# A change to a kernel

A Trainium2 kernel in Tile for eight cores. Each change is traced through the code before it is run; then its result is given, and at the end why.

## The inputs

From the reference program:

~~~python
kernel_name = 'mk_decoder_postln_d1_seqx_r8_719112'
~~~

The reference program's inputs, by name, type and shape, before any split over the cores:

~~~text
x: bfloat16 [32, 64, 128]
ctx_768: bfloat16 [32, 64, 96]
L0_attn_key_param_tokens: bfloat16 [512, 128]
L0_attn_value_param_tokens: bfloat16 [512, 128]
L0_xattn_Wq: bfloat16 [128, 1024]
L0_xattn_Wk: bfloat16 [96, 1024]
L0_xattn_Wv: bfloat16 [96, 1024]
L0_xattn_Wo: bfloat16 [1024, 128]
L0_xattn_bo: bfloat16 [128]
L0_ffn_W1: bfloat16 [8, 128, 512]
L0_ffn_b1: bfloat16 [8, 512]
L0_ffn_W2: bfloat16 [8, 512, 128]
L0_ffn_b2: bfloat16 [8, 128]
L0_ffn_Wr: bfloat16 [128, 8]
L0_ffn_br: bfloat16 [8]
~~~

## The kernel

This version passes the check below. Lines that stand in the diff are not repeated here, as marked.

~~~python
import concourse.bass as bass
import concourse.tile as tile
from concourse import mybir
from concourse.masks import make_identity
BF = mybir.dt.bfloat16
F32 = mybir.dt.float32
ACT = mybir.ActivationFunctionType
ALU = mybir.AluOpType
AX = mybir.AxisListType
NT = 2
def input_shard_spec():
    return {
# ... lines 13 to 18 stand in the diff
    out = outs[0]
    x_d = ins["x"].rearrange("b s d -> (b s) d")
# ... lines 21 to 34 stand in the diff
        ctx_sb = cst.tile([128, NT, 96], BF, name="ctx_sb")
        wk_sb = cst.tile([96, 1024], BF, name="wk_sb")
        wv_sb = cst.tile([96, 8, 2, 64], BF, name="wv_sb")
        wq_sb = cst.tile([128, 1024], BF, name="wq_sb")
        wo_sb = cst.tile([128, 8, 128], BF, name="wo_sb")
        bo_sb = cst.tile([128, 128], BF, name="bo_sb")
        w1_sb = cst.tile([128, 8, 128, 4], BF, name="w1_sb")
        w2_sb = cst.tile([128, 8, 4, 128], BF, name="w2_sb")
        b1_sb = cst.tile([128, 128, 4], BF, name="b1_sb")
# ... lines 44 to 52 stand in the diff
        act.dma_start(wk_sb[:], ins["L0_xattn_Wk"][:, :])
        sp.dma_start(wq_sb[:], ins["L0_xattn_Wq"][:, :])
        act.dma_start(v_sb[:], ins["L0_attn_value_param_tokens"].rearrange("(p c) d -> p c d", c=4))
        sp.dma_start(wv_sb[:], ins["L0_xattn_Wv"].rearrange("c (g a d) -> c g a d", a=2, d=64))
# ... lines 57 to 63 stand in the diff
        sp.dma_start(w1_sb[:, 4:8], w1_d[:, 4:8])
        sp.dma_start(b1_sb[0:8], ins["L0_ffn_b1"].rearrange("e (p c) -> e p c", c=4))
# ... lines 66 to 347 stand in the diff
~~~

## The check

Each version is built for the chip and then run in the instruction-level simulator with its race detector on. The run must end, and the outputs must be finite and agree with the reference within bounds. A version can fail by a data race, a semaphore race, a deadlock, NaN or inf, wrong values, a read of memory that it has not written, or a refusal by the build. The simulator fills memory that was never written with NaN and refuses most reads of bytes that still belong to an earlier tile. Tile gives a tile its slot at its first write; tiles of one tag take their slots in the order in which the code first writes them, while other ready work may be reordered; a deadlock over slots is found when the kernel is built. The race detector takes semaphore waits and drains, with what follows from them, as order. Queue order serves between TensorE's matmuls and transposes, except in the row-tile case below; on another engine it does not order a compute instruction's write after an earlier compute instruction's read, whatever the distance. It also counts as data races, when nothing orders them, two engines on one PSUM bank and 32-partition quadrant, reads included; two matmuls from different row tiles of one tiling mode into one bank and quadrant; and two Pool instructions in which different Q7 cores both read or both write the same 16 partitions, the cores being counted from each operand's start partition. A wait on an engine's compute instruction covers its earlier compute instructions. Most reads of SBUF or PSUM bytes last written under another tensor's name are refused, padding included.

## Change 1, to the kernel above

~~~diff
--- before.py
+++ after.py
@@ -13,6 +13,87 @@
         "x": (("core_a", "core_b", "hbm"), None, None),
         "ctx_768": (("core_a", "core_b", "hbm"), None, None),
     }
+NB = 8
+LAT = {"PE": 0.20, "DVE": 0.15, "ACT": 0.17, "POOL": 0.10}
+class Plan:
+    def __init__(self):
+        self.ops = {}
+    def op(self, name, cost, deps, fn, ps=(), ready=0.0, boost=0.0):
+        assert name not in self.ops, name
+        for d in deps:
+            assert d in self.ops, (name, d)
+        self.ops[name] = dict(name=name, cost=cost, deps=list(deps), fn=fn, ps=list(ps), ready=ready, boost=boost)
+    def order(self):
+        ops = self.ops
+        path = {}
+        succ = {n: [] for n in ops}
+        for n, o in ops.items():
+            for d in o["deps"]:
+                succ[d].append(n)
+        for n in reversed(list(ops)):
+            o = ops[n]
+            e, c = min(o["cost"].items(), key=lambda kv: kv[1])
+            path[n] = c + max([LAT[e] + path[s] for s in succ[n]], default=0.0) + o["boost"]
+        users = {}
+        for n, o in ops.items():
+            for p in o["ps"]:
+                users.setdefault(p, set()).add(n)
+        free = {e: 0.0 for e in LAT}
+        done, out = {}, []
+        banks = [0.0] * NB
+        held = {}
+        left = list(ops)
+        while left:
+            best = None
+            avail = min((b for i, b in enumerate(banks) if b is not None), default=None)
+            nfree = sum(b is not None for b in banks)
+            for n in left:
+                o = ops[n]
+                if any(d not in done for d in o["deps"]):
+                    continue
+                new = [p for p in o["ps"] if p not in held]
+                if len(new) > nfree:
+                    continue
+                r = max([done[d][0] + LAT[done[d][1]] for d in o["deps"]], default=0.0)
+                r = max(r, o["ready"])
+                if new:
+                    r = max(r, sorted(b for b in banks if b is not None)[len(new) - 1])
+                for e, c in o["cost"].items():
+                    st = max(r, free[e])
+                    key = (st + (c if len(o["cost"]) > 1 else 0.0) * 0.0, -path[n], c)
+                    if best is None or key < best[0]:
+                        best = (key, n, e, c, st, new)
+            assert best is not None, left
+            _, n, e, c, st, new = best
+            for m in left:
+                o = ops[m]
+                if m == n or e not in o["cost"] or path[m] <= path[n] or any(d not in done for d in o["deps"]):
+                    continue
+                nw = [p for p in o["ps"] if p not in held]
+                if len(nw) > nfree:
+                    continue
+                r = max([done[d][0] + LAT[done[d][1]] for d in o["deps"]] + [o["ready"], free[e]])
+                if nw:
+                    r = max(r, sorted(b for b in banks if b is not None)[len(nw) - 1])
+                if r < st + 0.5 * c and len(o["cost"]) == 1:
+                    n, c, st, new = m, o["cost"][e], r, nw
+            o = ops[n]
+            got = {}
+            for p in new:
+                i = min((i for i in range(NB) if banks[i] is not None), key=lambda i: banks[i])
+                banks[i] = None
+                held[p] = i
+                got[p] = i
+            free[e] = st + c
+            done[n] = (st + c, e)
+            left.remove(n)
+            for p in o["ps"]:
+                users[p].discard(n)
+                if not users[p]:
+                    banks[held[p]] = st + c + LAT[e]
+            out.append((st, n, e, got))
+        self.done = done
+        return out
 def kernel(tc: tile.TileContext, ins: dict, outs: list) -> None:
     nc = tc.nc
     pe, dve, act, pool, sp = nc.tensor, nc.vector, nc.scalar, nc.gpsimd, nc.sync
@@ -21,14 +102,9 @@
     ctx_d = ins["ctx_768"].rearrange("b s d -> (b s) d")
     with (
         tc.sbuf_pool(name="cst", bufs=1) as cst,
-        tc.sbuf_pool(name="wk", bufs=2) as wk,
-        tc.psum_pool(name="pbig", bufs=3) as pbig,
-        tc.psum_pool(name="psm", bufs=2) as psm,
+        tc.sbuf_pool(name="wk", bufs=1) as wk,
+        tc.psum_pool(name="psp", bufs=1) as psp,
     ):
-        def big(name):
-            return pbig.tile([128, 2, 512], F32, tag="big", name=name)
-        def small(name, dtype=F32):
-            return psm.tile([128, 512 if dtype == F32 else 1024], dtype, tag="sm", name=name)
         x_sb = cst.tile([128, NT, 128], BF, name="x_sb")
         k_sb = cst.tile([128, 4, 128], BF, name="k_sb")
         v_sb = cst.tile([128, 4, 128], BF, name="v_sb")
@@ -44,9 +120,6 @@
         b2_sb = cst.tile([128, 128], BF, name="b2_sb")
         wr_sb = cst.tile([128, 8], BF, name="wr_sb")
         br_sb = cst.tile([128, 8], BF, name="br_sb")
-        pool.memset(b1_sb[:], 0.0)
-        pool.memset(b2_sb[:], 0.0)
-        pool.memset(br_sb[:], 0.0)
         sp.dma_start(x_sb[:], x_d.rearrange("(t p) d -> p t d", p=128))
         act.dma_start(k_sb[:], ins["L0_attn_key_param_tokens"].rearrange("(p c) d -> p c d", c=4))
         sp.dma_start(ctx_sb[:], ctx_d.rearrange("(t p) d -> p t d", p=128))
@@ -57,7 +130,7 @@
         sp.dma_start(wo_sb[:], ins["L0_xattn_Wo"].rearrange("(g p) d -> p g d", p=128))
         sp.dma_start(bo_sb[:], ins["L0_xattn_bo"][:].partition_broadcast(128))
         sp.dma_start(wr_sb[:], ins["L0_ffn_Wr"][:, :])
-        sp.dma_start(br_sb[0:1, :], ins["L0_ffn_br"][:].unsqueeze(0))
+        sp.dma_start(br_sb[:], ins["L0_ffn_br"][:].partition_broadcast(128))
         w1_d = ins["L0_ffn_W1"].rearrange("e d (p c) -> d e p c", c=4)
         w2_d = ins["L0_ffn_W2"].rearrange("e (p c) d -> p e c d", c=4)
         sp.dma_start(w1_sb[:, 0:4], w1_d[:, 0:4])
@@ -66,282 +139,350 @@
         sp.dma_start(b2_sb[0:8, :], ins["L0_ffn_b2"][:, :])
         sp.dma_start(w2_sb[:, 0:4], w2_d[:, 0:4])
         sp.dma_start(w2_sb[:, 4:8], w2_d[:, 4:8])
+        warm = cst.tile([128, 512], BF, name="warm")
+        dve.memset(warm[:], 0.0)
         ident = cst.tile([128, 128], BF, name="ident")
         make_identity(nc, ident[:])
-        eall = cst.tile([128, 16, 64], BF, name="eall")
-        pool.tensor_copy(eall[:], ident[:, 0:16].unsqueeze(2).broadcast_to([128, 16, 64]))
-        onescol = cst.tile([128, 1], BF, name="onescol")
-        dve.memset(onescol[:], 1.0)
-        onesrow = cst.tile([128, 128], BF, name="onesrow")
-        dve.memset(onesrow[:], 1.0)
         hsum = cst.tile([128, 2], BF, name="hsum")
         dve.memset(hsum[:], 0.0)
         dve.memset(hsum[0:64, 0:1], 1.0)
         dve.memset(hsum[64:128, 1:2], 1.0)
         mhalf = cst.tile([128, 2], F32, name="mhalf")
         dve.memset(mhalf[:], -0.5)
+        eall = cst.tile([128, 16, 64], BF, name="eall")
+        pool.tensor_copy(eall[:], ident[:, 0:16].unsqueeze(2).broadcast_to([128, 16, 64]))
         nmax = [cst.tile([128, 128], BF, name=f"nmax{t}") for t in range(NT)]
         mpad = [cst.tile([128, 128], BF, name=f"mpad{t}") for t in range(NT)]
         for t in range(NT):
-            pool.memset(nmax[t][:], 0.0)
-            pool.memset(mpad[t][:], 0.0)
-        act.preload_act_table(ACT.Gelu)
-        xT = cst.tile([128, 256], BF, name="xT")
-        kT = cst.tile([128, 4, 128], BF, name="kT")
-        ps = small("xT_ps", BF)
-        for t in range(NT):
-            pe.transpose(ps[:, t * 128:(t + 1) * 128], x_sb[:, t, :], ident[:])
-        dve.tensor_copy(xT[:], ps[:, 0:256])
-        ps = small("kT_ps", BF)
-        for c in range(4):
-            pe.transpose(ps[:, c * 128:(c + 1) * 128], k_sb[:, c, :], ident[:])
-        dve.tensor_copy(kT[:].rearrange("p c s -> p (c s)"), ps[:, 0:512])
-        sc = big("sc_ps")
-        g = cst.tile([128, 4, 256], BF, name="g")
-        g2 = cst.tile([128, 4, 256], BF, name="g2")
-        for n in range(2):
-            for i in range(2):
-                pe.matmul(sc[:, n, i * 256:(i + 1) * 256], kT[:, 2 * n + i, :], xT[:], start=True, stop=True)
-            gn = g[:, 2 * n:2 * n + 2, :].rearrange("p c t -> p (c t)")
-            act.activation(gn, sc[:, n, :], ACT.Gelu)
-            dve.tensor_tensor(g2[:, 2 * n:2 * n + 2, :].rearrange("p c t -> p (c t)"), gn, gn, ALU.mult)
-        ctxT = cst.tile([96, 256], BF, name="ctxT")
-        ps = small("ctxT_ps", BF)
-        for t in range(NT):
-            pe.transpose(ps[0:96, t * 128:(t + 1) * 128], ctx_sb[:, t, :], ident[:])
-        dve.tensor_copy(ctxT[:], ps[0:96, 0:256])
-        keyT = cst.tile([128, 8, 256], BF, name="keyT")
-        for q in range(2):
-            p2 = big("keyT_ps")
-            for i in range(4):
-                j = 4 * q + i
-                pe.matmul(p2[:, i // 2, (i % 2) * 256:(i % 2) * 256 + 256], wk_sb[:, j * 128:(j + 1) * 128], ctxT[:], start=True, stop=True)
-            for i in range(2):
-                dst = keyT[:, 4 * q + 2 * i:4 * q + 2 * i + 2, :].rearrange("p c t -> p (c t)")
-                if i == 0:
-                    dve.tensor_copy(dst, p2[:, i, :])
-                else:
-                    act.copy(dst, p2[:, i, :])
-        wqT = cst.tile([128, 8, 128], BF, name="wqT")
-        ps = small("wqT_ps", BF)
-        for j in range(8):
-            pe.transpose(ps[:, j * 128:(j + 1) * 128], wq_sb[:, j * 128:(j + 1) * 128], ident[:])
-        dve.tensor_scalar(wqT[:].rearrange("p c d -> p (c d)"), ps[:], 0.125, None, ALU.mult)
-        kq = cst.tile([128, 4, 16, 64], BF, name="kq")
-        for q in range(4):
-            p2 = big("kq_ps")
-            for i in range(2):
-                for a in range(2):
-                    j = 2 * q + i
-                    r = slice(64 * a, 64 * a + 64)
-                    pe.matmul(p2[:, a, i * 256:(i + 1) * 256], wqT[r, j, :], keyT[r, j, :], start=True, stop=True)
-            for a in range(2):
-                src = p2[:, a, :].rearrange("p (g b k) -> p g b k", g=2, b=4)
-                dst = kq[:, :, 4 * q + a:4 * q + a + 3:2, :].rearrange("p b g k -> p g b k")
-                if a == 0:
+            dve.memset(nmax[t][:], 0.0)
+            dve.memset(mpad[t][:], 0.0)
+        dve.memset(b1_sb[:], 0.0)
+        dve.memset(b2_sb[:], 0.0)
+        pl = Plan()
+        op = pl.op
+        P = {}
+        BFP = set()
+        W = 0.43e-3
+        def PE(c):
+            return {"PE": c}
+        def V(c):
+            return {"DVE": c}
+        def A(c):
+            return {"ACT": c}
+        def G(c):
+            return {"POOL": c}
+        def EV(cols, bf=False):
+            return {"DVE": 0.065 + cols * (0.52e-3 if bf else 1.04e-3), "ACT": 0.05 + cols * 0.835e-3}
+        def copy(e, dst, src, scale=None):
+            if e == "DVE":
+                if scale is None:
                     dve.tensor_copy(dst, src)
                 else:
-                    act.copy(dst, src)
-        v2 = cst.tile([128, 4, 512], BF, name="v2")
-        for b2 in range(2):
-            p2 = big("v2_ps")
-            for i in range(2):
-                b = 2 * b2 + i
+                    dve.tensor_scalar(dst, src, scale, None, ALU.mult)
+            elif scale is None:
+                act.copy(dst, src)
+            else:
+                act.activation(dst, src, ACT.Copy, scale=scale)
+        def sb(name, shape, dtype=F32):
+            return wk.tile([128] + shape, dtype, tag=name, name=name)
+        xT = [sb(f"xT{t}", [128], BF) for t in range(NT)]
+        kT = sb("kT", [4, 128], BF)
+        ctxT = cst.tile([96, 256], BF, name="ctxT")
+        g = [sb(f"g{t}", [4, 128], BF) for t in range(NT)]
+        wqT = [sb(f"wqT{n}", [4, 128], BF) for n in range(2)]
+        keyT = [[sb(f"keyT{t}{n}", [4, 128], BF) for n in range(2)] for t in range(NT)]
+        kq = [[sb(f"kq{t}{n}", [2, 8, 64], BF) for n in range(2)] for t in range(NT)]
+        v2 = [[sb(f"v2{t}{b}", [512], BF) for b in range(2)] for t in range(NT)]
+        def f_warm(e):
+            for _ in range(5):
+                pe.matmul(P["warm"][:, 0:512], warm[:, 0:128], warm[:, 0:512], start=True, stop=True)
+        op("warm", PE(1.2), [], f_warm, ps=["warm"], ready=0.7)
+        op("tabg", A(1.283), [], lambda e: act.preload_act_table(ACT.Gelu), ready=1.5)
+        for t in range(NT):
+            BFP.add(f"xTp{t}")
+            op(f"xTp{t}", PE(0.11), ["warm"], lambda e, t=t: pe.transpose(P[f"xTp{t}"][:, 0:128], x_sb[:, t, :], ident[:]), ps=[f"xTp{t}"], ready=2.4)
+            op(f"xTc{t}", V(0.14), [f"xTp{t}"], lambda e, t=t: copy(e, xT[t][:], P[f"xTp{t}"][:, 0:128]), ps=[f"xTp{t}"])
+        BFP.add("kTp")
+        def f(e):
+            for c in range(4):
+                pe.transpose(P["kTp"][:, c * 128:(c + 1) * 128], k_sb[:, c, :], ident[:])
+        op("kTp", PE(0.43), ["warm"], f, ps=["kTp"], ready=2.9)
+        op("kTc", V(0.33), ["kTp"], lambda e: copy(e, kT[:].rearrange("p c s -> p (c s)"), P["kTp"][:, 0:512]), ps=["kTp"])
+        for t in range(NT):
+            def f(e, t=t):
+                for c in range(4):
+                    pe.matmul(P[f"sc{t}"][:, c * 128:(c + 1) * 128], kT[:, c, :], xT[t][:], start=True, stop=True)
+            op(f"sc{t}", PE(0.4), [f"xTc{t}", "kTc"], f, ps=[f"sc{t}"])
+            op(f"gelu{t}", A(0.478), [f"sc{t}", "tabg"], lambda e, t=t: act.activation(g[t][:].rearrange("p c t -> p (c t)"), P[f"sc{t}"][:, :], ACT.Gelu), ps=[f"sc{t}"])
+        op("tabe", A(1.283), ["gelu0", "gelu1"], lambda e: act.preload_act_table(ACT.Exp))
+        BFP.add("ctxTp")
+        def f(e):
+            for t in range(NT):
+                pe.transpose(P["ctxTp"][0:96, t * 128:(t + 1) * 128], ctx_sb[:, t, :], ident[:])
+        op("ctxTp", PE(0.2), ["warm"], f, ps=["ctxTp"], ready=3.1)
+        op("ctxTc", {"DVE": 0.2, "ACT": 0.28}, ["ctxTp"], lambda e: copy(e, ctxT[:], P["ctxTp"][0:96, 0:256]), ps=["ctxTp"])
+        for n in range(2):
+            BFP.add(f"wqTp{n}")
+            def f(e, n=n):
+                for i in range(4):
+                    j = 4 * n + i
+                    pe.transpose(P[f"wqTp{n}"][:, i * 128:(i + 1) * 128], wq_sb[:, j * 128:(j + 1) * 128], ident[:])
+            op(f"wqTp{n}", PE(512 * W), ["warm"], f, ps=[f"wqTp{n}"], ready=4.7)
+            op(f"wqTc{n}", EV(512, True), [f"wqTp{n}"], lambda e, n=n: copy(e, wqT[n][:].rearrange("p c d -> p (c d)"), P[f"wqTp{n}"][:, 0:512], 0.125), ps=[f"wqTp{n}"])
+        for t in range(NT):
+            for n in range(2):
+                def f(e, t=t, n=n):
+                    for i in range(4):
+                        j = 4 * n + i
+                        pe.matmul(P[f"keyTp{t}{n}"][:, i * 128:(i + 1) * 128], wk_sb[:, j * 128:(j + 1) * 128], ctxT[:, t * 128:(t + 1) * 128], start=True, stop=True)
+                op(f"keyTp{t}{n}", PE(512 * W), ["ctxTc"], f, ps=[f"keyTp{t}{n}"], ready=3.9)
+                op(f"keyTc{t}{n}", EV(512), [f"keyTp{t}{n}"], lambda e, t=t, n=n: copy(e, keyT[t][n][:].rearrange("p c t -> p (c t)"), P[f"keyTp{t}{n}"][:, :]), ps=[f"keyTp{t}{n}"])
+                def f(e, t=t, n=n):
+                    for i in range(4):
+                        for a in range(2):
+                            r = slice(64 * a, 64 * a + 64)
+                            pe.matmul(P[f"kqp{t}{n}{a}"][:, i * 128:(i + 1) * 128], wqT[n][r, i, :], keyT[t][n][r, i, :], start=True, stop=True)
+                op(f"kqp{t}{n}", PE(512 * W), [f"keyTc{t}{n}", f"wqTc{n}"], f, ps=[f"kqp{t}{n}{a}" for a in range(2)])
                 for a in range(2):
-                    pe.matmul(p2[64 * a:64 * a + 64, i, :], ctxT[:, b * 64:(b + 1) * 64], wv_sb[:, :, a, :], start=True, stop=True)
-            dve.tensor_copy(v2[:, 2 * b2, :], p2[:, 0, :])
-            act.copy(v2[:, 2 * b2 + 1, :], p2[:, 1, :])
-        def layernorm_stats(r, t, i):
-            st = wk.tile([128, 6], F32, tag="bnst", name=f"st{i}{t}")
-            mv = wk.tile([128, 2], F32, tag="bnmv", name=f"mv{i}{t}")
-            ve = wk.tile([128, 1], F32, tag="ve", name=f"ve{i}{t}")
-            rstd = wk.tile([128, 1], F32, tag="rstd", name=f"rstd{i}{t}")
-            dve.bn_stats(st[:], r)
-            dve.bn_aggr(mv[:], st[:])
-            dve.tensor_scalar(ve[:], mv[:, 1:2], 1e-5, None, ALU.add)
-            pool.tensor_tensor(rstd[:], ve[:], mhalf[:, 0:1], ALU.pow)
-            return mv[:, 0:1], rstd[:]
-        o_stage = cst.tile([128, NT, 128], BF, name="o_stage")
-        x1T = cst.tile([128, 256], BF, name="x1T")
-        for t in range(NT):
-            ts = slice(t * 128, (t + 1) * 128)
-            oa = small(f"oa{t}")
-            for c in range(4):
-                pe.matmul(oa[:, 128:129], g2[:, c, ts], onescol[:], start=(c == 0), stop=(c == 3))
-            for c in range(4):
-                pe.matmul(oa[:, 0:128], g[:, c, ts], v_sb[:, c, :], start=(c == 0), stop=(c == 3))
-            ssn = wk.tile([128, 1], F32, tag="ssn", name=f"ssn{t}")
-            cs = wk.tile([128, 1], F32, tag="cs", name=f"cs{t}")
-            dve.tensor_scalar(ssn[:], oa[:, 128:129], 1.0 / 512, None, ALU.mult)
-            pool.tensor_tensor(cs[:], ssn[:], mhalf[:, 0:1], ALU.pow)
-            r1 = wk.tile([128, 128], F32, tag="r1", name=f"r1{t}")
-            dve.scalar_tensor_tensor(r1[:], oa[:, 0:128], cs[:], x_sb[:, t, :], ALU.mult, ALU.add)
-            m1, s1 = layernorm_stats(r1[:], t, 1)
-            x1 = wk.tile([128, 128], BF, tag="x1", name=f"x1{t}")
-            dve.tensor_scalar(x1[:], r1[:], m1, s1, ALU.subtract, ALU.mult)
-            x1b = wk.tile([128, 128], F32, tag="x1b", name=f"x1b{t}")
-            dve.tensor_scalar(x1b[:], r1[:], m1, s1, ALU.subtract, ALU.mult)
-            pool.tensor_tensor(x1b[:], x1b[:], bo_sb[:], ALU.add)
-            ps = small(f"x1T_ps{t}", BF)
-            pe.transpose(ps[:, 0:128], x1[:], ident[:])
-            dve.tensor_copy(x1T[:, ts], ps[:, 0:128])
-            s = big(f"s{t}")
-            for n in range(2):
-                for b2 in range(2):
+                    op(f"kqc{t}{n}{a}", EV(512), [f"kqp{t}{n}"],
+                       lambda e, t=t, n=n, a=a: copy(e, kq[t][n][:, :, a::2, :], P[f"kqp{t}{n}{a}"][:].rearrange("p (g b k) -> p b g k", g=4, b=2)), ps=[f"kqp{t}{n}{a}"])
+            for b2 in range(2):
+                def f(e, t=t, b2=b2):
                     b = 2 * t + b2
-                    pe.matmul(
-                        s[64 * b2:64 * b2 + 64, n, :],
-                        x1T[:, t * 128 + 64 * b2:t * 128 + 64 * b2 + 64],
-                        kq[:, b, 8 * n:8 * n + 8, :],
-                        start=True, stop=True,
-                    )
-                dve.tensor_reduce(nmax[t][:, 8 * n:8 * n + 8], s[:, n, :].rearrange("p (h k) -> p h k", h=8), AX.X, ALU.max, negate=True)
-            sT = big(f"sT{t}")
-            for j in range(8):
-                for b2 in range(2):
-                    b = 2 * t + b2
-                    pe.matmul(
-                        sT[:, j // 4, (j % 4) * 128 + 64 * b2:(j % 4) * 128 + 64 * b2 + 64],
-                        kq[:, b, 2 * j:2 * j + 2, :],
-                        x1T[:, t * 128 + 64 * b2:t * 128 + 64 * b2 + 64],
-                        start=(j % 4 == 0 and b2 == 0), stop=False, skip_group_check=True,
-                    )
-            ps = small(f"nmT_ps{t}", BF)
-            pe.transpose(ps[:, 0:128], nmax[t][:], ident[:])
-            nmT = wk.tile([128, 128], BF, tag="nmT", name=f"nmT{t}")
-            dve.tensor_copy(nmT[:], ps[:, 0:128])
-            eT = wk.tile([128, 8, 128], BF, tag="eT", name=f"eT{t}")
-            for n in range(2):
-                for jj in range(4):
-                    j = 4 * n + jj
-                    pe.matmul(
-                        sT[:, n, jj * 128:(jj + 1) * 128],
-                        eall[:, 2 * j:2 * j + 2, :].rearrange("p h k -> p (h k)"),
-                        nmT[:],
-                        start=False, stop=True, skip_group_check=True,
-                    )
-                act.activation(eT[:, 4 * n:4 * n + 4, :].rearrange("p j t -> p (j t)"), sT[:, n, :], ACT.Exp)
-            S = small(f"S{t}")
-            for j in range(8):
-                pe.matmul(S[:, 2 * j:2 * j + 2], eT[:, j, :], hsum[:], start=True, stop=True)
-            R = wk.tile([128, 16], F32, tag="R", name=f"R{t}")
-            dve.reciprocal(R[:], S[:, 0:16])
-            o = big(f"o{t}")
-            for j in range(8):
-                for a in range(2):
+                    for a in range(2):
+                        pe.matmul(P[f"v2p{b}"][64 * a:64 * a + 64, :], ctxT[:, b * 64:(b + 1) * 64], wv_sb[:, :, a, :], start=True, stop=True)
+                op(f"v2p{t}{b2}", PE(512 * W), ["ctxTc"], f, ps=[f"v2p{2 * t + b2}"], ready=5.8)
+                op(f"v2c{t}{b2}", EV(512), [f"v2p{t}{b2}"], lambda e, t=t, b2=b2: copy(e, v2[t][b2][:], P[f"v2p{2 * t + b2}"][:, :]), ps=[f"v2p{2 * t + b2}"])
+        st_o = [cst.tile([128, 128], BF, name=f"o_st{t}") for t in range(NT)]
+        def ln(t, i, r, rn):
+            st, mv, ve, rs = sb(f"st{t}{i}", [6]), sb(f"mv{t}{i}", [2]), sb(f"ve{t}{i}", [1]), sb(f"rs{t}{i}", [1])
+            op(f"bn{t}{i}", V(0.202), [rn], lambda e: dve.bn_stats(st[:], r))
+            op(f"ag{t}{i}", V(0.075), [f"bn{t}{i}"], lambda e: dve.bn_aggr(mv[:], st[:]))
+            op(f"ve{t}{i}", V(0.069), [f"ag{t}{i}"], lambda e: dve.tensor_scalar(ve[:], mv[:, 1:2], 1e-5, None, ALU.add))
+            op(f"rs{t}{i}", G(0.505), [f"ve{t}{i}"], lambda e: pool.tensor_tensor(rs[:], ve[:], mhalf[:, 0:1], ALU.pow))
+            return mv[:, 0:1], rs[:]
+        def chain(t):
+            T = str(t)
+            def ps(name):
+                return P[name + T]
+            def f(e):
+                for c in range(4):
+                    pe.matmul(ps("gr")[:, 0:128], g[t][:, c, :], g[t][:, c, :], start=(c == 0), stop=(c == 3))
+            op("gr" + T, PE(512 * W), ["gelu" + T], f, ps=["gr" + T])
+            def f(e):
+                for c in range(4):
+                    pe.matmul(ps("oc")[:, 0:128], g[t][:, c, :], v_sb[:, c, :], start=(c == 0), stop=(c == 3))
+            op("oc" + T, PE(512 * W), ["gelu" + T], f, ps=["oc" + T], ready=5.0)
+            ssn, cs, junk = sb("ssn" + T, [1]), sb("cs" + T, [1]), sb("junk" + T, [128], BF)
+            r1 = sb("r1" + T, [128])
+            op("ss" + T, V(0.263), ["gr" + T], lambda e: dve.scalar_tensor_tensor(junk[:], ps("gr")[:, 0:128], 1.0 / 512, ident[:], ALU.mult, ALU.mult, accum_out=ssn[:]), ps=["gr" + T])
+            op("cs" + T, G(0.505), ["ss" + T], lambda e: pool.tensor_tensor(cs[:], ssn[:], mhalf[:, 0:1], ALU.pow))
+            op("r1" + T, V(0.263), ["cs" + T, "oc" + T], lambda e: dve.scalar_tensor_tensor(r1[:], ps("oc")[:, 0:128], cs[:], x_sb[:, t, :], ALU.mult, ALU.add), ps=["oc" + T])
+            m1, s1 = ln(t, 1, r1[:], "r1" + T)
+            x1 = sb("x1" + T, [128], BF)
+            x1T = sb("x1T" + T, [128], BF)
+            BFP.add("x1Tp" + T)
+            op("x1" + T, V(0.256), [f"rs{t}1"], lambda e: dve.tensor_scalar(x1[:], r1[:], m1, s1, ALU.subtract, ALU.mult))
+            op("x1Tp" + T, PE(0.06), ["x1" + T], lambda e: pe.transpose(ps("x1Tp")[:, 0:128], x1[:], ident[:]), ps=["x1Tp" + T])
+            op("x1Tc" + T, V(0.131), ["x1Tp" + T], lambda e: dve.tensor_copy(x1T[:], ps("x1Tp")[:, 0:128]), ps=["x1Tp" + T])
+            x1b, ms = sb("x1b" + T, [128]), sb("ms" + T, [1])
+            def f(e):
+                pool.tensor_scalar(ms[:], m1, s1, -1.0, ALU.mult, ALU.mult)
+                pool.tensor_scalar(x1b[:], r1[:], s1, ms[:], ALU.mult, ALU.add)
+                pool.tensor_tensor(x1b[:], x1b[:], bo_sb[:], ALU.add)
+            op("x1b" + T, G(1.2), [f"rs{t}1"], f)
+            for n in range(2):
+                kd = [f"kqc{t}{n}{a}" for a in range(2)]
+                def f(e, n=n):
                     for b2 in range(2):
-                        b = 2 * t + b2
                         pe.matmul(
-                            o[64 * b2:64 * b2 + 64, a, j * 64:(j + 1) * 64],
-                            eT[64 * a:64 * a + 64, j, 64 * b2:64 * b2 + 64],
-                            v2[64 * a:64 * a + 64, b, j * 64:(j + 1) * 64],
+                            ps(f"s{n}")[64 * b2:64 * b2 + 64, :], x1T[:, 64 * b2:64 * b2 + 64], kq[t][n][:, b2, :, :],
                             start=True, stop=True,
                         )
-            on = wk.tile([128, 8, 2, 64], BF, tag="on", name=f"on{t}")
+                op(f"s{n}" + T, PE(512 * W), ["x1Tc" + T] + kd, f, ps=[f"s{n}" + T], boost=0.3)
+                op(f"mx{n}" + T, V(0.6), [f"s{n}" + T], lambda e, n=n: dve.tensor_reduce(nmax[t][:, 8 * n:8 * n + 8], ps(f"s{n}")[:].rearrange("p (h k) -> p h k", h=8), AX.X, ALU.max, negate=True), ps=[f"s{n}" + T])
+            for n in range(2):
+                kd = [f"kqc{t}{n}{a}" for a in range(2)]
+                def f(e, n=n):
+                    for i in range(4):
+                        for b2 in range(2):
+                            pe.matmul(
+                                ps(f"sT{n}")[:, i * 128 + 64 * b2:i * 128 + 64 * b2 + 64],
+                                kq[t][n][:, b2, 2 * i:2 * i + 2, :],
+                                x1T[:, 64 * b2:64 * b2 + 64],
+                                start=(i == 0 and b2 == 0), stop=False, skip_group_check=True,
+                            )
+                op(f"sT{n}" + T, PE(512 * W), [f"s1" + T], f, ps=[f"sT{n}" + T])
+            nmT = sb("nmT" + T, [128], BF)
+            eT = [sb(f"eT{n}" + T, [4, 128], BF) for n in range(2)]
+            BFP.add("nmTp" + T)
+            op("nmTp" + T, PE(0.06), ["mx0" + T, "mx1" + T], lambda e: pe.transpose(ps("nmTp")[:, 0:128], nmax[t][:], ident[:]), ps=["nmTp" + T])
+            op("nmTc" + T, V(0.131), ["nmTp" + T], lambda e: dve.tensor_copy(nmT[:], ps("nmTp")[:, 0:128]), ps=["nmTp" + T])
+            for n in range(2):
+                def f(e, n=n):
+                    for i in range(4):
+                        j = 4 * n + i
+                        pe.matmul(
+                            ps(f"sT{n}")[:, i * 128:(i + 1) * 128],
+                            eall[:, 2 * j:2 * j + 2, :].rearrange("p h k -> p (h k)"),
+                            nmT[:],
+                            start=False, stop=True, skip_group_check=True,
+                        )
+                op(f"ea{n}" + T, PE(512 * W), ["nmTc" + T, f"sT{n}" + T], f, ps=[f"sT{n}" + T])
+                op(f"exp{n}" + T, A(0.478), [f"ea{n}" + T, "tabe"], lambda e, n=n: act.activation(eT[n][:].rearrange("p j t -> p (j t)"), ps(f"sT{n}")[:], ACT.Exp), ps=[f"sT{n}" + T])
+            for n in range(2):
+                def f(e, n=n):
+                    for i in range(4):
+                        j = 4 * n + i
+                        for a in range(2):
+                            for b2 in range(2):
+                                pe.matmul(
+                                    ps(f"o{a}")[64 * b2:64 * b2 + 64, j * 64:(j + 1) * 64],
+                                    eT[n][64 * a:64 * a + 64, i, 64 * b2:64 * b2 + 64],
+                                    v2[t][b2][64 * a:64 * a + 64, j * 64:(j + 1) * 64],
+                                    start=True, stop=True,
+                                )
+                op(f"o{n}" + T, PE(0.15), [f"exp{n}" + T, f"v2c{t}0", f"v2c{t}1"], f, ps=["o0" + T, "o1" + T])
+            def f(e):
+                for j in range(8):
+                    pe.matmul(ps("S")[:, 2 * j:2 * j + 2], eT[j // 4][:, j % 4, :], hsum[:], start=True, stop=True)
+            op("S" + T, PE(0.3), ["exp1" + T, "exp0" + T], f, ps=["S" + T], boost=0.05)
+            R = sb("R" + T, [16])
+            on = sb("on" + T, [8, 2, 64], BF)
+            op("R" + T, V(0.165), ["S" + T], lambda e: dve.reciprocal(R[:], ps("S")[:, 0:16]), ps=["S" + T])
             for a in range(2):
-                dve.tensor_tensor(
+                op(f"on{a}" + T, V(0.602), ["R" + T, "o0" + T, "o1" + T], lambda e, a=a: dve.tensor_tensor(
                     on[:, :, a, :],
-                    o[:, a, :].rearrange("p (g d) -> p g d", g=8),
+                    ps(f"o{a}")[:].rearrange("p (g d) -> p g d", g=8),
                     R[:, a::2].unsqueeze(2).broadcast_to([128, 8, 64]),
                     ALU.mult,
-                )
-            oT = wk.tile([128, 8, 128], BF, tag="oT", name=f"oT{t}")
-            ps = small(f"oT_ps{t}", BF)
-            for j in range(8):
-                pe.transpose(ps[:, j * 128:(j + 1) * 128], on[:, j, :, :].rearrange("p a d -> p (a d)"), ident[:])
-            for n in range(2):
-                dst = oT[:, 4 * n:4 * n + 4, :].rearrange("p j t -> p (j t)")
-                src = ps[:, 512 * n:512 * n + 512]
-                if n == 0:
-                    dve.tensor_copy(dst, src)
-                else:
-                    act.copy(dst, src)
-            y = small(f"y{t}")
-            for j in range(8):
-                pe.matmul(y[:, 0:128], oT[:, j, :], wo_sb[:, j, :], start=(j == 0), stop=(j == 7))
-            r2 = wk.tile([128, 128], F32, tag="r2", name=f"r2{t}")
-            dve.tensor_tensor(r2[:], y[:, 0:128], x1b[:], ALU.add)
-            m2, s2 = layernorm_stats(r2[:], t, 2)
-            x2 = wk.tile([128, 128], BF, tag="x2", name=f"x2{t}")
-            dve.tensor_scalar(x2[:], r2[:], m2, s2, ALU.subtract, ALU.mult)
-            x2f = wk.tile([128, 128], F32, tag="x2f", name=f"x2f{t}")
-            dve.tensor_scalar(x2f[:], r2[:], m2, s2, ALU.subtract, ALU.mult)
-            ps = small(f"x2T_ps{t}", BF)
-            pe.transpose(ps[:, 0:128], x2[:], ident[:])
-            x2T = wk.tile([128, 128], BF, tag="x2T", name=f"x2T{t}")
-            dve.tensor_copy(x2T[:], ps[:, 0:128])
-            lg = small(f"lg{t}")
-            pe.matmul(lg[:, 0:8], onesrow[:], br_sb[:], start=True, stop=False)
-            pe.matmul(lg[:, 0:8], x2T[:], wr_sb[:], start=False, stop=True)
-            nmx = wk.tile([128, 1], F32, tag="nmx", name=f"nmx{t}")
-            dve.tensor_reduce(nmx[:], lg[:, 0:8], AX.X, ALU.max, negate=True)
-            dve.tensor_scalar(mpad[t][:, 0:8], lg[:, 0:8], nmx[:], 0.0, ALU.add, ALU.is_ge)
-            mskf = wk.tile([128, 8], F32, tag="mskf", name=f"mskf{t}")
-            dve.tensor_scalar(mskf[:], lg[:, 0:8], nmx[:], 0.0, ALU.add, ALU.is_ge)
-            lgs = wk.tile([128, 8], F32, tag="lgs", name=f"lgs{t}")
-            dve.tensor_scalar(lgs[:], lg[:, 0:8], nmx[:], None, ALU.add)
-            th = wk.tile([128, 8], F32, tag="th", name=f"th{t}")
-            act.activation(th[:], lgs[:], ACT.Tanh, scale=0.5)
-            dve.tensor_scalar(th[:], th[:], -1.0, 1.0, ALU.mult, ALU.add)
-            dve.reciprocal(th[:], th[:])
-            gs = wk.tile([128, 1], F32, tag="gs", name=f"gs{t}")
-            dve.reduce_sum(gs[:], th[:], AX.X)
-            dve.tensor_scalar(gs[:], gs[:], 2.0, -8.0, ALU.mult, ALU.add)
-            gate = wk.tile([128, 1], F32, tag="gate", name=f"gate{t}")
-            dve.reciprocal(gate[:], gs[:])
-            M = big(f"M{t}")
-            for e in range(8):
-                pe.matmul(
-                    M[:, e // 4, (e % 4) * 128:(e % 4) * 128 + 128],
-                    mpad[t][:, e:e + 1].broadcast_to([128, 128]),
-                    ident[:], start=True, stop=True,
-                )
-            xm = wk.tile([128, 8, 128], BF, tag="xm", name=f"xm{t}")
-            for n in range(2):
-                dve.tensor_tensor(
-                    xm[:, 4 * n:4 * n + 4, :],
-                    M[:, n, :].rearrange("p (e t) -> p e t", e=4),
+                ), ps=[f"o{a}" + T])
+            oT = [sb(f"oT{n}" + T, [4, 128], BF) for n in range(2)]
+            for n in range(2):
+                BFP.add(f"oTp{n}" + T)
+                def f(e, n=n):
+                    for i in range(4):
+                        pe.transpose(ps(f"oTp{n}")[:, i * 128:(i + 1) * 128], on[:, 4 * n + i, :, :].rearrange("p a d -> p (a d)"), ident[:])
+                op(f"oTp{n}" + T, PE(512 * W), ["on0" + T, "on1" + T], f, ps=[f"oTp{n}" + T])
+                op(f"oTc{n}" + T, EV(512, True), [f"oTp{n}" + T], lambda e, n=n: copy(e, oT[n][:].rearrange("p j t -> p (j t)"), ps(f"oTp{n}")[:, 0:512]), ps=[f"oTp{n}" + T])
+            for n in range(2):
+                def f(e, n=n):
+                    for i in range(4):
+                        pe.matmul(ps("y")[:, 0:128], oT[n][:, i, :], wo_sb[:, 4 * n + i, :], start=(n == 0 and i == 0), stop=(n == 1 and i == 3))
+                op(f"y{n}" + T, PE(512 * W), [f"oTc{n}" + T] + ([f"y0" + T] if n else []), f, ps=["y" + T])
+            r2 = sb("r2" + T, [128])
+            op("r2" + T, V(0.202), ["y1" + T, "x1b" + T], lambda e: dve.tensor_tensor(r2[:], ps("y")[:, 0:128], x1b[:], ALU.add), ps=["y" + T])
+            m2, s2 = ln(t, 2, r2[:], "r2" + T)
+            x2, x2T, x2f, ms2 = sb("x2" + T, [128], BF), sb("x2T" + T, [128], BF), sb("x2f" + T, [128]), sb("ms2" + T, [1])
+            BFP.add("x2Tp" + T)
+            op("x2" + T, V(0.196), [f"ag{t}2"], lambda e: dve.tensor_scalar(x2[:], r2[:], m2, None, ALU.subtract))
+            op("x2Tp" + T, PE(0.06), ["x2" + T], lambda e: pe.transpose(ps("x2Tp")[:, 0:128], x2[:], ident[:]), ps=["x2Tp" + T])
+            op("x2Tc" + T, {"DVE": 0.131, "ACT": 0.16}, ["x2Tp" + T], lambda e: copy(e, x2T[:], ps("x2Tp")[:, 0:128]), ps=["x2Tp" + T])
+            def f(e):
+                pool.tensor_scalar(ms2[:], m2, s2, -1.0, ALU.mult, ALU.mult)
+                pool.tensor_scalar(x2f[:], r2[:], s2, ms2[:], ALU.mult, ALU.add)
+            op("x2f" + T, G(0.75), [f"rs{t}2"], f)
+            lgs, mx, mskf = sb("lgs" + T, [8]), sb("mx" + T, [1]), sb("mskf" + T, [8])
+            mr = sb("mr" + T, [8], BF)
+            op("lg" + T, PE(0.03), ["x2Tc" + T], lambda e: pe.matmul(ps("lg")[:, 0:8], x2T[:], wr_sb[:], start=True, stop=True), ps=["lg" + T])
+            op("lgs" + T, V(0.138), ["lg" + T, f"rs{t}2"], lambda e: dve.scalar_tensor_tensor(lgs[:], ps("lg")[:, 0:8], s2, br_sb[:], ALU.mult, ALU.add), ps=["lg" + T])
+            op("mxl" + T, V(0.077), ["lgs" + T], lambda e: dve.tensor_reduce(mx[:], lgs[:], AX.X, ALU.max))
+            op("mr" + T, V(0.194), ["mxl" + T], lambda e: dve.tensor_scalar(mr[:], lgs[:], mx[:], s2, ALU.is_ge, ALU.mult))
+            op("msk" + T, V(0.133), ["mxl" + T], lambda e: dve.tensor_scalar(mskf[:], lgs[:], mx[:], None, ALU.is_ge))
+            op("mpad" + T, G(0.13), ["msk" + T], lambda e: pool.tensor_copy(mpad[t][:, 0:8], mskf[:]))
+            xm = [sb(f"xm{n}" + T, [4, 128], BF) for n in range(2)]
+            for n in range(2):
+                def f(e, n=n):
+                    for i in range(4):
+                        pe.matmul(ps(f"M{n}")[:, i * 128:(i + 1) * 128], mr[:, 4 * n + i:4 * n + i + 1].broadcast_to([128, 128]), ident[:], start=True, stop=True)
+                op(f"M{n}" + T, PE(512 * W), ["mr" + T], f, ps=[f"M{n}" + T])
+                op(f"xm{n}" + T, V(0.602), [f"M{n}" + T], lambda e, n=n: dve.tensor_tensor(
+                    xm[n][:],
+                    ps(f"M{n}")[:].rearrange("p (e t) -> p e t", e=4),
                     x2T[:].unsqueeze(1).broadcast_to([128, 4, 128]),
                     ALU.mult,
-                )
-            ps = small(f"mT_ps{t}")
-            pe.matmul(ps[:, 0:128], mpad[t][:], ident[:], start=True, stop=True)
-            mT = wk.tile([128, 128], BF, tag="mT", name=f"mT{t}")
-            dve.tensor_copy(mT[:], ps[:, 0:128])
-            pre = small(f"pre{t}")
-            for c in range(4):
-                pe.matmul(pre[:, c * 128:(c + 1) * 128], b1_sb[:, :, c], mT[:], start=(c == 0), stop=False, skip_group_check=True)
-            for e in range(8):
+                ), ps=[f"M{n}" + T])
+            mT = sb("mT" + T, [128], BF)
+            op("mTp" + T, PE(0.06), ["mpad" + T], lambda e: pe.matmul(ps("mTp")[:, 0:128], mpad[t][:], ident[:], start=True, stop=True), ps=["mTp" + T])
+            op("mTc" + T, A(0.158), ["mTp" + T], lambda e: copy(e, mT[:], ps("mTp")[:, 0:128]), ps=["mTp" + T])
+        def chain2(t):
+            T = str(t)
+            def ps(name):
+                return P[name + T]
+            lgs, mx, mskf = [wkt[n + T] for n in ("lgs", "mx", "mskf")]
+            nh, th, rt, gs, gate = sb("nh" + T, [1]), sb("th" + T, [8]), sb("rt" + T, [8]), sb("gs" + T, [1]), sb("gate" + T, [1])
+            op("nh" + T, G(0.151), ["mxl" + T], lambda e: pool.tensor_scalar(nh[:], mx[:], -0.5, 0.0, ALU.mult, ALU.add))
+            op("th" + T, A(0.193), ["nh" + T, "tabh"], lambda e: act.activation(th[:], lgs[:], ACT.Tanh, bias=nh[:], scale=0.5))
+            op("th2" + T, G(0.157), ["th" + T], lambda e: pool.tensor_scalar(th[:], th[:], -1.0, 1.0, ALU.mult, ALU.add))
+            op("rt" + T, V(0.119), ["th2" + T], lambda e: dve.reciprocal(rt[:], th[:]))
+            op("gs" + T, V(0.077), ["rt" + T], lambda e: dve.reduce_sum(gs[:], rt[:], AX.X))
+            op("gs2" + T, G(0.151), ["gs" + T], lambda e: pool.tensor_scalar(gs[:], gs[:], 2.0, -8.0, ALU.mult, ALU.add))
+            op("gate" + T, V(0.075), ["gs2" + T], lambda e: dve.reciprocal(gate[:], gs[:]))
+            for n in range(2):
+                def f(e, n=n):
+                    for i in range(4):
+                        for c in range(4):
+                            pe.matmul(ps("pre")[:, c * 128:(c + 1) * 128], w1_sb[:, 4 * n + i, :, c], wkt[f"xm{n}" + T][:, i, :], start=(n == 0 and i == 0 and c == 0), stop=False, skip_group_check=True)
+                op(f"pre{n}" + T, PE(2048 * W), [f"xm{n}" + T] + (["pre0" + T] if n else []), f, ps=["pre" + T], ready=9.0 + 1.6 * n)
+            def f(e):
                 for c in range(4):
-                    pe.matmul(pre[:, c * 128:(c + 1) * 128], w1_sb[:, e, :, c], xm[:, e, :], start=False, stop=(e == 7), skip_group_check=True)
-            h = wk.tile([128, 4, 128], BF, tag="h", name=f"h{t}")
-            act.activation(h[:].rearrange("p c t -> p (c t)"), pre[:], ACT.Gelu)
-            ya = big(f"ya{t}")
-            for n in range(2):
-                for c in range(4):
-                    pe.matmul(ya[:, n, :], h[:, c, :], w2_sb[:, 4 * n:4 * n + 4, c, :], start=(c == 0), stop=(c == 3))
-            ym = wk.tile([128, 8, 128], BF, tag="ym", name=f"ym{t}")
-            for i in range(4):
-                act.activation(ym[:, i, :], ya[:, 0, i * 128:(i + 1) * 128], ACT.Copy, scale=mskf[:, i:i + 1])
-            dve.tensor_tensor(
-                ym[:, 4:8, :],
-                ya[:, 1, :].rearrange("p (e d) -> p e d", e=4),
-                mskf[:, 4:8].unsqueeze(2).broadcast_to([128, 4, 128]),
-                ALU.mult,
-            )
-            z = small(f"z{t}")
-            pe.matmul(z[:, 0:128], mT[:], b2_sb[:], start=True, stop=False)
-            for e in range(8):
-                pe.matmul(z[:, 0:128], ident[:], ym[:, e, :], start=False, stop=(e == 7))
-            r3 = wk.tile([128, 128], F32, tag="r3", name=f"r3{t}")
-            dve.scalar_tensor_tensor(r3[:], z[:, 0:128], gate[:], x2f[:], ALU.mult, ALU.add)
-            m3, s3 = layernorm_stats(r3[:], t, 3)
-            dve.tensor_scalar(o_stage[:, t, :], r3[:], m3, s3, ALU.subtract, ALU.mult)
-        every = cst.tile([128, 8, NT * 128], BF, name="every")
-        mine = o_stage[:].rearrange("p t d -> p (t d)")
-        with tc.collective(replica_groups=[list(range(8))], shared_outs=[every[:]], sems=1) as cc:
-            (recv,) = cc.sems
-            inc = cc.remote_dma_broadcast_einops(every[:], mine, remote_sem=recv, repeat="R p f -> S p R f")
-            cc.wait_inc(recv, inc, acquire=[every[:]])
-        of = out.rearrange("b s d -> (b s) d").rearrange("(r t p) d -> p r t d", r=8, p=128)
-        sp.dma_start(of, every[:].rearrange("p r (t d) -> p r t d", t=NT))
+                    pe.matmul(ps("pre")[:, c * 128:(c + 1) * 128], b1_sb[:, :, c], wkt["mT" + T][:], start=False, stop=True, skip_group_check=True)
+            op("preb" + T, PE(512 * W), ["pre1" + T, "mTc" + T], f, ps=["pre" + T])
+            h = sb("h" + T, [4, 128], BF)
+            op("h" + T, A(0.478), ["preb" + T, "tabh"], lambda e: act.activation(h[:].rearrange("p c t -> p (c t)"), ps("pre")[:], ACT.Gelu), ps=["pre" + T])
+            ym = [sb(f"ym{n}" + T, [4, 128], BF) for n in range(2)]
+            def select(e, n):
+                if e == "ACT":
+                    for i in range(4):
+                        act.activation(ym[n][:, i, :], ps(f"ya{n}")[:, i * 128:(i + 1) * 128], ACT.Copy, scale=mskf[:, 4 * n + i:4 * n + i + 1])
+                else:
+                    dve.tensor_tensor(
+                        ym[n][:],
+                        ps(f"ya{n}")[:].rearrange("p (e d) -> p e d", e=4),
+                        mskf[:, 4 * n:4 * n + 4].unsqueeze(2).broadcast_to([128, 4, 128]),
+                        ALU.mult,
+                    )
+            for n in range(2):
+                def f(e, n=n):
+                    for c in range(4):
+                        pe.matmul(ps(f"ya{n}")[:], h[:, c, :], w2_sb[:, 4 * n:4 * n + 4, c, :], start=(c == 0), stop=(c == 3))
+                op(f"ya{n}" + T, PE(2048 * W), ["h" + T], f, ps=[f"ya{n}" + T])
+                op(f"ym{n}" + T, {"DVE": 0.602, "ACT": 1.0}, [f"ya{n}" + T], lambda e, n=n: select(e, n), ps=[f"ya{n}" + T])
+            op("z" + T, PE(128 * W), ["mTc" + T], lambda e: pe.matmul(ps("z")[:, 0:128], wkt["mT" + T][:], b2_sb[:], start=True, stop=False), ps=["z" + T])
+            for n in range(2):
+                def f(e, n=n):
+                    for i in range(4):
+                        pe.matmul(ps("z")[:, 0:128], ident[:], ym[n][:, i, :], start=False, stop=(n == 1 and i == 3))
+                op(f"z{n}" + T, PE(512 * W), [f"ym{n}" + T, "z" + T] + (["z0" + T] if n else []), f, ps=["z" + T])
+            r3 = sb("r3" + T, [128])
+            op("r3" + T, V(0.263), ["z1" + T, "gate" + T, "x2f" + T], lambda e: dve.scalar_tensor_tensor(r3[:], ps("z")[:, 0:128], gate[:], wkt["x2f" + T][:], ALU.mult, ALU.add), ps=["z" + T])
+            m3, s3 = ln(t, 3, r3[:], "r3" + T)
+            op("out" + T, V(0.256), [f"rs{t}3"], lambda e: dve.tensor_scalar(st_o[t][:], r3[:], m3, s3, ALU.subtract, ALU.mult))
+        wkt = {}
+        sb0 = sb
+        def sb(name, shape, dtype=F32):
+            wkt[name] = sb0(name, shape, dtype)
+            return wkt[name]
+        for t in range(NT):
+            chain(t)
+        op("tabh", A(1.283), [f"exp{n}{t}" for n in range(2) for t in range(NT)], lambda e: act.preload_act_table(ACT.Gelu))
+        for t in range(NT):
+            chain2(t)
+        order = pl.order()
+        ET = mybir.EngineType
+        with tc.manual_schedule(engines={ET.PE, ET.DVE, ET.Activation, ET.Pool}):
+            for st, n, e, got in order:
+                for p, i in got.items():
+                    P[p] = psp.tile([128, 1024 if p in BFP else 512], BF if p in BFP else F32, tag=f"bank{i}", name=f"{p}_ps")
+                pl.ops[n]["fn"](e)
+        every = [cst.tile([128, 8, 128], BF, name=f"every{t}") for t in range(NT)]
+        of = out.rearrange("b s d -> (b s) d").rearrange("(r t q j) d -> t r q (j d)", r=8, t=NT, q=16)
+        with tc.collective(replica_groups=[list(range(8))], shared_outs=[v[:] for v in every], sems=NT) as cc:
+            incs = [
+                cc.remote_dma_broadcast_einops(every[t][:], st_o[t][:], remote_sem=cc.sems[t], repeat="R (q j) d -> S (R q) j d", sizes={"j": 8})
+                for t in range(NT)
+            ]
+            for t in range(NT):
+                cc.wait_inc(cc.sems[t], incs[t], acquire=[every[t][:]])
+        for t in range(NT):
+            sp.dma_start(of[t], every[t][:].rearrange("(r q) j d -> r q (j d)", q=16))
~~~

### Trace

1. Hunks in order.
 - Hunk 1 adds `Plan`, a host-side list scheduler with 8 banks.
 - Hunk 2 replaces `pbig`/`psm` with `psp` (bufs=1, tags `bank0..7`) and sets `wk` to bufs=1.
 - Hunk 3 removes three `pool.memset` calls on `b1_sb`, `b2_sb`, `br_sb`, which stood ahead of the loads.
 - Hunk 4 loads `br_sb` by `partition_broadcast(128)`.
 - Hunk 5 adds `warm`, drops `onescol`/`onesrow`, and puts `dve.memset` of `nmax`, `mpad`, `b1_sb`, `b2_sb` after all loads. It recasts the body as ops run under `manual_schedule`, rewrites the norm and router algebra, and splits `every` into two tiles with two semaphores.

2. PSUM space and slots. Each tile is `[128, 512]` F32 or `[128, 1024]` BF, so 2 KiB. Eight tags with one buffer each fill the 16 KiB exactly. A bank returns to the planner only when `users[p]` is empty, that is, after the last op naming it has been emitted. With bank i taken by `xTp0`, its next owner is created only after `xTc0` was written in the code. Emission is one topological list, so each tile waits only on earlier instructions. No slot cycle appears.

3. Could row tiles collide? `kqp` uses rows 0-63 and 64-127 as K, writing `P[f"kqp{t}{n}{a}"]`, a bank per `a`. The `o` matmuls write `ps(f"o{a}")`, again a bank per row tile, with `b2` selecting the column tile. Consecutive row tiles therefore never share a bank.

4. Accumulation flags. `sT{n}` starts only at `i == 0 and b2 == 0`. Its output covers 128 partitions, so the whole bank is cleared; the other seven writes overwrite clear columns, and `ea` then adds. `pre` starts once (n=0, i=0, c=0), and `preb` comes last through its dependency on `pre1`. `z` starts with the bias matmul, and `z0`, `z1` follow by named dependencies. The Trainium skill's PSUM page gives exactly this rule: a first matmul clears the bits of its bank, and later ones overwrite where a bit is clear and add where it is set.

5. Is a data dependency missing from an op's list? `sT0` depends only on `s1`, yet reads `kq[t][0]`; `kd` is computed there and unused. `s1` waits for `kqc{t}1{a}` only. If `kqc{t}00` were emitted after `sT0`, the read would precede the write. The n=0 and n=1 copies have nearly equal path lengths, n=0 comes first in the list, and `x1Tc` waits on a long chain (gelu, gram, two Pool pows). By the planner's costs, the n=0 copies should be placed well before. This stays a small risk.

6. Algebra. `x2` is now `r2 - m2` without the scale; `lgs` multiplies the logits by `s2` and adds `br_sb`, now loaded on every partition. `mr` is mask times `s2`, so `xm` holds the normalised x2 for the selected expert. `th` is tanh(0.5·lgs − 0.5·mx), and `2*sum − 8` of 1/(1−th) gives the softmax sum. The gram diagonal times 1/512 gives the old `ssn`. Values agree.

7. Name checks. Tags such as `x10`, `r10`, `ms20`, `v200` are distinct, and op names such as `z0` (T=0) and `z00` differ too. Lambdas in loops bind `t`, `n`, `a` by default arguments.

8. Bias tiles. The loads are `sp.dma_start(b1_sb[0:8], ins["L0_ffn_b1"]...)` and `sp.dma_start(b2_sb[0:8, :], ins["L0_ffn_b2"][:, :])`. The old zeroing came before these lines, so rows 0-7 held the data and rows 8-127 held zero. The new `dve.memset(b1_sb[:], 0.0)` and `dve.memset(b2_sb[:], 0.0)` come after both loads in the code and cover all 128 partitions, rows 0-7 included. Does anything reload them? The rest of the diff contains no further write to either tile.

9. Order of those writes. Tile tracks a write after a write on the same tile, so the memset waits for the DMA and wins. It is not a race; the final content is zero everywhere. First reader: `preb` with `b1_sb[:, :, c]` as stationary, c=0, 1, 2, 3 alike, contributes 0. Second reader: `z` with `b2_sb[:]` contributes 0. For expert e, the terms b1[e] inside the Gelu and b2[e] before the gate both vanish from every token. The result is finite.

10. Size of the error. It depends on how `setup_float32` draws the FFN biases, which is not printed. With nonzero draws, both the hidden layer and the gated output shift, and the final norm carries this into the output. With zero biases nothing would change.

11. Output exchange. `every[t]` has partitions (R q) = 8·16 = 128 and free j·d = 1024. Token r·256 + t·128 + q·8 + j matches `of`. The final store's SBUF view `(r q) j d -> r q (j d)` steps partitions in its second dim, which the Trainium skill's DMA page warns is mis-addressed when it reaches the queue in that form. The r and q steps on the SBUF side are one uniform row step, and whether the builder folds or splits them is not visible. Each semaphore has one broadcast and one wait, so no shared count arises.

12. Weighing. The certain finding is step 9: on every schedule, `b1_sb` and `b2_sb` are zero when read. The missing edge in step 5 and the SBUF view in step 11 are only possible faults. The forecast is finite but wrong outputs, unless the drawn biases are zero or too small to show.

Verdict before the run: it gives wrong values (chance of passing: 27 in 100).

### Result

The version read memory that it had not written, or went out of bounds.

~~~text
concourse.bass_interp.WorkerFailure: Worker process crashed during simulation: 1 (exit code 1), 2 (exit code 1), 3 (exit code 1), 4 (exit code 1), 5 (exit code 1), 6 (exit code 1), 7 (exit code 1), 8 (exit code 1)
Worker 1 raised ValueError: every0_890: access pattern [[16384, 8], [1, 16384]] at element offset 0, with 2-byte elements, spans bytes [0, 32768) of each partition, counted from the tensor's first byte there, but the tensor's bytes there are [0, 2048). On trn2 a run past the end does not wrap into the next partition: it lands on whatever is allocated after the tensor in the same one. Keep the access inside the tensor, or allocate one tensor that covers the whole range
(The other workers' errors are in this exception's `raised`, and on stderr.)
~~~

## Why change 1 failed

Another version passed the same check. Against the failing version:

~~~diff
--- before.py
+++ after.py
@@ -120,6 +120,8 @@
         b2_sb = cst.tile([128, 128], BF, name="b2_sb")
         wr_sb = cst.tile([128, 8], BF, name="wr_sb")
         br_sb = cst.tile([128, 8], BF, name="br_sb")
+        dve.memset(b1_sb[:], 0.0)
+        dve.memset(b2_sb[:], 0.0)
         sp.dma_start(x_sb[:], x_d.rearrange("(t p) d -> p t d", p=128))
         act.dma_start(k_sb[:], ins["L0_attn_key_param_tokens"].rearrange("(p c) d -> p c d", c=4))
         sp.dma_start(ctx_sb[:], ctx_d.rearrange("(t p) d -> p t d", p=128))
@@ -156,8 +158,6 @@
         for t in range(NT):
             dve.memset(nmax[t][:], 0.0)
             dve.memset(mpad[t][:], 0.0)
-        dve.memset(b1_sb[:], 0.0)
-        dve.memset(b2_sb[:], 0.0)
         pl = Plan()
         op = pl.op
         P = {}
@@ -273,7 +273,7 @@
                 for c in range(4):
                     pe.matmul(ps("oc")[:, 0:128], g[t][:, c, :], v_sb[:, c, :], start=(c == 0), stop=(c == 3))
             op("oc" + T, PE(512 * W), ["gelu" + T], f, ps=["oc" + T], ready=5.0)
-            ssn, cs, junk = sb("ssn" + T, [1]), sb("cs" + T, [1]), sb("junk" + T, [128], BF)
+            ssn, cs, junk = sb("ssn" + T, [1]), sb("cs" + T, [1]), sb("junk" + T, [128])
             r1 = sb("r1" + T, [128])
             op("ss" + T, V(0.263), ["gr" + T], lambda e: dve.scalar_tensor_tensor(junk[:], ps("gr")[:, 0:128], 1.0 / 512, ident[:], ALU.mult, ALU.mult, accum_out=ssn[:]), ps=["gr" + T])
             op("cs" + T, G(0.505), ["ss" + T], lambda e: pool.tensor_tensor(cs[:], ssn[:], mhalf[:, 0:1], ALU.pow))
@@ -485,4 +485,4 @@
             for t in range(NT):
                 cc.wait_inc(cc.sems[t], incs[t], acquire=[every[t][:]])
         for t in range(NT):
-            sp.dma_start(of[t], every[t][:].rearrange("(r q) j d -> r q (j d)", q=16))
+            sp.dma_start(of[t], every[t][:].rearrange("p j d -> p (j d)"))
~~~

The final store reads `every[t][:].rearrange("(r q) j d -> r q (j d)", q=16)`. Each `every` tile is `[128, 8, 128]` BF, so a partition holds 8·128 = 1024 elements, or 2048 bytes.

The view keeps `r` as its leading dim. `r` steps 16 rows, 16·1024 = 16384 elements, with count 8. `q` steps one row, 1024 elements, with count 16, and `(j d)` is a unit run of 1024. Flat, `q` and `(j d)` join into one run of 16·1024 = 16384. That is the printed `[[16384, 8], [1, 16384]]`: 32768 bytes asked of a partition that owns 2048.

The message says that a run past the end does not wrap into the next partition. The Trainium skill's DMA page gives the rule behind it: the partition comes from dim 0 alone, and later dims run on inside that partition. Here only eight partitions (0, 16, … 112) would be read, each far past its row.

The line `every[t][:].rearrange("p j d -> p (j d)")` keeps all 128 partitions in dim 0 with a run of 1024. That cures the addressing.

A chip would be harmed (not run): the page says such a DMA builds, runs and reads whatever is allocated next, which would go to the output.

The trace in hindsight. Step 11 reached the place but left it open. It quoted the view, recalled the warning, then wrote that the r and q steps "are one uniform row step" and that folding "is not visible", and step 12 ranked the view as only possible. The multiplication was never done. With `q=16` and 1024 elements per row, `r` steps 16384 and `q` steps 1024, so `q` joins the 1024-element run exactly, while `r` stands alone as dim 0. Joined or not, `q` is a later dim that steps whole partitions, which the rule forbids. The earlier kernel's store, `every[:].rearrange("p r (t d) -> p r t d", t=NT)`, kept `p` whole in front, and that protected it.

Steps 8 and 9 describe a real second fault, the lost biases, but whether the outputs would have shown it was not seen, since the store stopped the simulation. The passing version does not have it: both memsets now stand before the loads. That version also makes `junk` F32, which the message does not concern.

Step 5's missing edge is untouched by the repair, and the passing version was not stopped by it.

To carry over. When a DMA's SBUF view splits the partition dim, multiply out each step: if any dim after the first steps whole rows, compare the resulting run with the tile's bytes per partition.
